# A change to a kernel

A Trainium2 kernel in raw Bass. Each change is traced through the code before it is run; then its result is given, and at the end why.

## The inputs

The reference program's inputs, by name, type and shape:

~~~text
x: float32 [3125, 256]
src: int32 [103125]
dst: int32 [103125]
L0_gnn_Wq: float32 [256, 256]
L0_gnn_Wk: float32 [256, 256]
L0_gnn_Wv: float32 [256, 256]
L0_gnn_ln_g: float32 [256]
L0_gnn_ln_b: float32 [256]
L0_gnn_W1: float32 [256, 1024]
L0_gnn_b1: float32 [1024]
L0_gnn_alpha: float32 [1024]
L0_gnn_W2: float32 [1024, 256]
L0_gnn_b2: float32 [256]
L0_mix_Wqkv: float32 [768, 256]
L0_mix_bqkv: float32 [768]
L0_mix_Wproj: float32 [256, 256]
L0_mix_bproj: float32 [256]
L0_mix_temperature: float32 [1, 8, 1, 1]
L0_ffn_Wr: float32 [256, 8]
L0_ffn_br: float32 [8]
L0_ffn_ln_g: float32 [8, 256]
L0_ffn_ln_b: float32 [8, 256]
L0_ffn_W1: float32 [8, 256, 1024]
L0_ffn_b1: float32 [8, 1024]
L0_ffn_W2: float32 [8, 1024, 256]
L0_ffn_b2: float32 [8, 256]
~~~

## The kernel

This version passes the check below. Parts that the changes do not touch are left out, as marked.

~~~python
from contextlib import ExitStack
import numpy as np
import concourse.bass as bass
from concourse import mybir
F32 = mybir.dt.float32
BF16 = mybir.dt.bfloat16
I32 = mybir.dt.int32
ALU = mybir.AluOpType
ACT = mybir.ActivationFunctionType
AX = mybir.AxisListType
ds = bass.ds
N = 3125
F = 256
FC = F // 128
TP = 125
NT = N // TP
# ... lines 17 to 19 left out
HM = 8
DM = F // HM
NPAIR = DM * (DM - 1) // 2
PB = 124
NPB = NPAIR // PB
V1 = DM + 1
# ... lines 26 to 53 left out
HW = HM // 2 * V1
FD = HG * (DG + 1)
FAR = 60000.0
NEX = 8
# ... lines 58 to 68 left out
SCALE = float(DM) ** 0.25
# ... lines 70 to 75 left out
    def __init__(self, eng, sem, base=0):
        self.eng, self.sem, self.base, self.n = eng, sem, base, 0
# ... lines 78 to 94 left out
def wait(eng, sem, value):
    if not isinstance(value, int) or value > 0:
        eng.wait_ge(sem, value)
# ... lines 98 to 107 left out
        for sem in self.held:
            self.nc.gpsimd.sem_clear(sem)
            self.nc.release_semaphore(sem)
    def sb(self, name, shape, dt=F32):
        return self.stack.enter_context(self.nc.sbuf_tensor(name, list(shape), dt))
    def ps(self, name, shape, dt=F32):
        return self.stack.enter_context(self.nc.psum_tensor(name, list(shape), dt))
    def sem(self, name):
        self.held.append(self.nc.alloc_semaphore(name))
        return self.held[-1]
# ... lines 118 to 160 left out
        before, last_tile = s.sb("before", [NT, TILES]), s.sb("last_tile", [NT, 3])
# ... lines 162 to 558 left out
        act.activation(self.parts[u % 2][:, :, 1, :], self.heads(self.rest[u % 2][:, :]), ACT.Copy).then_inc(self.middle, 1)
    def dve_last(self, dve, u):
        dve.wait_ge(self.middle, u + 1)
        dve.tensor_tensor(self.parts[u % 2][:, :, 2, :], self.heads(self.rest[u % 2][:, :]), self.parts[u % 2][:, :, 1, :],
                          ALU.subtract).then_inc(self.split, 1)
    def pe_turn(self, pe, u, identb):
        pe.wait_ge(self.split, u + 1)
        wait(pe, self.ready, u)
        for h in range(HM):
            mm = pe.transpose(self.turn_ps[:, h, 0:TP], self.parts[u % 2][:, h, :, :].rearrange("p a d -> p (a d)"),
                              identb[0:TP, 0:TP])
        return mm
    def act_turn_out(self, act, u):
        act.wait_ge(self.turned, u + 1)
        act.activation(self.turned_parts[u % 2][:, :, 0:TP], self.turn_ps[:, :, 0:TP], ACT.Copy).then_inc(self.ready, 1)
def load_step(eng, table, s, most):
    return eng.value_load(table[0:1, ds(s, 1)], min_val=0, max_val=most)
def micro_steps_of(i):
    out = []
    if i < COEF_MICRO:
        out += [("k prep", *divmod(i, 9))] if i < 9 * NT else []
        out += [("k", *divmod(i - LEAD, 9))] if i >= LEAD else []
        return out
    if i < COEF_MICRO + KEEP + HM + 2:
        out.append(("coef", 0, i - COEF_MICRO - KEEP))
    i -= Q_MICRO
    if 0 <= i <= 9 * NT:
        out.append(("q prep", *divmod(i, 9)))
    if LEAD <= i < LEAD + 9 * NT:
        out.append(("q", *divmod(i - LEAD, 9)))
    elif i >= LEAD + 9 * NT:
        out.append(("end", 0, i - LEAD - 9 * NT))
    return out
def micros(n, c):
    i = 4 * n + c
    return range(i + i // EXTRA, i + 1 + (i + 1) // EXTRA)
def stage_edges_and_mix(nc, a, t):
    x = t.mix
    with Memory(nc) as s:
        ring = t.ring
        blocks, NBUF, IOTAS = x.blocks, AHEAD + 1, 7 + 2 * G
        q_win = [s.sb(f"q_win{i}", [128, G, F]) for i in range(2)]
        later = [s.sb(f"later{i}", [128, G, 128], BF16) for i in range(2)]
        place = s.sb("place", [128, G, 128], BF16)
        beside = s.sb("beside", [128, 128], BF16)
        off_one, off_row = s.sb("off_one", [1, 128], BF16), s.sb("off_row", [1, G, 128], BF16)
        less_place = s.sb("less_place", [128, G, TILES])
        spread = [s.sb(f"spread{i}", [128, G, 128]) for i in range(AHEAD + 1)]
        idx = [s.sb(f"idx{i}", [128, G, L], I32) for i in range(6)]
        score = s.sb("score", [128, L, G, HG])
        own = s.sb("own", [128, L, G * HG])
        less = [s.sb(f"less{i}", [128, L, G, HG]) for i in range(2)]
        val = [s.sb(f"val{i}", [128, G, L, HG, DG + 1]) for i in range(2)]
        part = [s.sb(f"part{i}", [128, G, FD]) for i in range(2)]
        xn_flat, taken = t.xn_buf[:, :, :].rearrange("p t f -> p (t f)"), [9 * F]
        def spare(parts, *shape):
            at, size = taken[0], int(np.prod(shape))
            taken[0] += size
            flat = xn_flat[0:parts, at:at + size]
            names = "abc"[:len(shape)]
            return flat if len(shape) == 1 else flat.rearrange(f"p ({' '.join(names)}) -> p {' '.join(names)}", **dict(zip(names[1:], shape[1:])))
        kv = [spare(TP, 2 * F) for j in range(2)]
        qT = [spare(128, 2, FC, TP) for j in range(2)]
# ... lines 622 to 633 stand in the diff
        tile_banks = [s.ps(f"tile_bank{i}", [128, 512]) for i in range(2)]
        bank_t = s.ps("bank_t", [128, 512])
        turn_ps = bank_t[0:3 * DM, :].bitcast(BF16).rearrange("p (h n) -> p h n", h=HM)
        bank_f, bank_g, bank_l, bank_o, bank_f2 = (s.ps(n, [128, 512]) for n in ("bank_f", "bank_g", "bank_l", "bank_o", "bank_f2"))
        q_ps = [b[:, 0:F] for b in tile_banks]
        where_ps = tile_banks[0][:, F:F + G * T3C].rearrange("p (g c) -> p g c", g=G)
        w_ps = tile_banks[0][:, F + 128:F + 128 + L * HG].rearrange("p (s h) -> p s h", h=HG)
        local_ps = tile_banks[1][:, F:2 * F].rearrange("p (g r) -> p g r", g=G)
        kf_ps = [b[0:TP, 0:NPAIR] for b in (bank_f, bank_f2)]
        gT_ps = [b[:, 0:NPAIR] for b in (bank_g, bank_o)]
        pair_sum_ps = [b[0:PB, :].rearrange("p (b h d) -> p h b d", h=HM // 2, b=NPB) for b in (bank_g, bank_o)]
        pair_sum = [kv[i][0:PB, :].rearrange("p (h b d) -> p h b d", h=HM // 2, b=NPB) for i in range(2)]
# ... lines 646 to 652 stand in the diff
        rs_ps = [b[0:PB, 0:NPB * V1].rearrange("p (b e) -> p b e", b=NPB) for b in (bank_f, bank_f2)]
        m_ps = bank_g[:, 0:2 * V1].rearrange("p (a e) -> p a e", a=2)
        qf_ps = [b[0:PB, 0:NPB * TP].rearrange("p (b n) -> p b n", b=NPB) for b in (bank_f, bank_f2)]
        y_banks = (bank_g, bank_o)
        y_ps, norm_ps = ([b[:, at:at + FC * TP].rearrange("p (k n) -> p k n", k=FC) for b in y_banks] for at in (0, FC * TP))
        qT_ps = bank_l[:, 0:FC * TP].rearrange("p (k n) -> p k n", k=FC)
        out_ps = bank_l[0:TP, FC * TP:FC * TP + F]
        blocks_in, q_in, landed, part_out = (x.blocks_in, s.sems("q_win_in", 2), s.gather_sems("landed", 8),
                                             s.sems("part_out", 2))
        compared, found, idx_ready, where_read, local_found, gap_ready, spread_ready, places, w_ready = (
            s.sem("e_" + n) for n in ("compared", "found", "idx", "where_read", "local_found", "gap", "spread_read", "places", "w_ps"))
        q_ready, q_read, reduced = (s.sems("e_" + n, G) for n in ("q", "q_read", "reduced"))
        scored, top_ready, less_ready, exp_ready, val_ready, act_val_ready, folded, folding, carrier = (
            s.sem("e_" + n) for n in ("scored", "top", "less", "exp", "val", "act_val", "folded", "folding", "carrier"))
        level_split, level_in = s.sem("level_split"), s.sem("level_in")
        c_in, x_in, added, iotas = x.c_in, s.sems("q_x_in", 2), s.sem("added"), s.sem("iotas")
        late_ready, late_read = s.sem("late_ready"), s.sem("late_read")
# ... lines 670 to 677 stand in the diff
        q_ = Unit(s, "mq", scratch, turn_ps, lambda eng, u: eng.wait_ge(late_read, 2 * NT), lambda u: t.x_all[:, u, :], SCALE * SCALE,
                  x.q_factor[:, :])
        block = s.block()
        @block.gpsimd
        def _(pool):
            for n in range(TILES):
                pool.wait_ge(idx_ready, n + 1)
                for g in range(G):
                    wait(pool, (val_ready, act_val_ready)[g], n - RING + 1)
                    pool.sem_inc(carrier, 1)
                    for e in range(L):
                        pool.indirect_dma_start(out=ring[:, n % RING, g * L + e, :], out_offset=None, in_=t.kv_tab,
                                                in_offset=bass.IndirectOffsetOnAxis(ap=idx[n % 6][:, g, e:e + 1], axis=0)
                                                ).then_inc(landed[n % RING * 2 + g], 16)
        @block.sync
        def _(sp):
            def next_blocks(n):
                wait(sp, found, n - NBUF + 1)
                load_blocks(sp, t, n, blocks_in[n % NBUF])
            def load_q(n):
                for g in range(G):
                    wait(sp, q_ready[g], n - 1)
                for g in range(G):
                    first = load_step(sp, t.first_node, g * TILES + n, N - 1)
                    sp.dma_start(q_win[n % 2][:, g, :], t.q_tab[ds(first, 128), :]).then_inc(q_in[n % 2], 16)
            def load_x(u):
                wait(sp, added, u - 1)
                sp.dma_start(x_tile[u % 2][:, :], a["x"][u * TP:(u + 1) * TP, :]).then_inc(x_in[u % 2], 16)
            for n in range(2):
                load_q(n)
            for n in range(NBUF, AHEAD + 3):
                next_blocks(n)
            for n in range(TILES):
                if n + AHEAD + 3 < TILES:
                    next_blocks(n + AHEAD + 3)
                if n + 2 < TILES:
                    load_q(n + 2)
                for c in range(4):
                    for i in micros(n, c):
                        for kind, u, k in micro_steps_of(i):
                            if kind == "q prep" and k == 8:
                                load_x(u)
            for j in range(2):
                sp.wait_ge(part_out[j], 16 * len(range(j, TILES, 2)))
        @block.vector
        def _(dve):
            def compare(n):
                if n < NBUF:
                    dve.wait_ge(x.first_in[n], G * 32)
                else:
                    dve.wait_ge(blocks_in[n % NBUF], G * 32 * (n // NBUF))
                wait(dve, local_found, n - 1)
                dve.scalar_tensor_tensor(later[n % 2][:, :, :], place[:, :, :], float(128 * G * n),
                                         bcast(blocks[n % NBUF][:, :, 2 * T3C:].bitcast(F32), 128, G, 128), ALU.add, ALU.is_ge
                                         ).then_inc(compared, 1)
            def times_q(n, g):
                dve.wait_ge(landed[n % RING * 2 + g], 16 * L * (n // RING + 1))
                dve.wait_ge(q_ready[g], n + 1)
                if g == 0:
                    wait(dve, w_ready, n)
                else:
                    dve.wait_ge(gap_ready, min(n + AHEAD, TILES))
# ... lines 740 to 821 left out
            def coef(h):
                if h == -1:
                    dve.wait_ge(g_turned, 3)
                    for half in range(2):
                        coef_order(dve.tensor_copy(x.g_acc[:, 4 * half:4 * half + 4, :, 1:V1].rearrange("p h b e -> p b h e"),
                                                   turned_ps[half].rearrange("p b (h e) -> p b h e", e=DM)))
                    for half in range(2):
                        coef_order(dve.tensor_tensor(pair_sum[half], pair_sum_ps[half],
                                                     bcast(x.pairT[:, :, :].unsqueeze(1), PB, HM // 2, NPB, DM), ALU.mult))
                        coef_order(dve.tensor_reduce(x.g_acc[:, 4 * half:4 * half + 4, :, 0], pair_sum[half], AX.X, ALU.add))
                    dve.sem_inc(g_read, 1)
                elif 0 <= h < HM:
                    dve.wait_ge(rs_ready, h + 1)
                    coef_order(dve.tensor_tensor(x.g_acc[:, h, :, :], x.g_acc[:, h, :, :], rs_ps[h % 2], ALU.subtract))
                    dve.tensor_scalar(x.g_acc[:, h, :, :], x.g_acc[:, h, :, :], 0.25, None, ALU.mult).then_inc(m_half, 1)
                elif h == HM + 1:
                    dve.wait_ge(m_ready, HM)
                    for h in range(HM):
                        at, half, own = slice(32 * (h % 4), 32 * (h % 4) + 32), h // 4, h % 4
                        for kind, (to, cols) in enumerate(((x.coef_v, slice(1, V1)), (x.coef_n, slice(0, 1)))):
                            mine = slice(own * V1 + cols.start, own * V1 + cols.stop)
                            square, linear, m = (x.slv_acc[at, 0, half, mine], x.slv_acc[at, 1, half, mine], m_ps[at, half, cols])
# ... lines 844 to 846 left out
                            dve.scalar_tensor_tensor(to[at, 0, half, col, :], square, 0.5, m, ALU.mult, ALU.subtract)
                            dve.tensor_scalar(to[at, 1, half, col, :], linear, SCALE ** 2, None, ALU.mult)
                    last = x.slv_acc[0:1, 2, :, :].rearrange("p a (h e) -> p a h e", h=HM // 2)
                    for half in range(2):
                        dve.tensor_scalar(level[:, 0, half, :, :], last[:, half, :, 1:V1], SCALE ** 4, None, ALU.mult)
                        for own in (0, 2):
                            to = level[:, 1, half, 2 - own:4 - own, :]
                            coef_order(dve.tensor_scalar(to, bcast(last[:, half, own:own + 2, 0:1], 1, 2, DM), SCALE ** 4, None, ALU.mult))
# ... lines 855 to 859 left out
                    sums = x.g_acc[:, :, :, :].rearrange("p h b e -> p (h b) e")
                    dve.tensor_copy(x.g_norm[:, :, :, :].rearrange("p h b e -> p (h b) e"), bcast(sums[:, :, 0:1], PB, HM * NPB, DM)
                                    ).then_inc(coef_ready, 1)
            def divide(u):
                dve.wait_ge(inv_ready, u + 1)
                dve.tensor_tensor(yT[u % 2], y_ps[u % 2], inv[:, :, :], ALU.mult).then_inc(y_ready, 1)
            def add_bias(u):
                dve.wait_ge(out_ready, u + 1)
                wait(dve, added, u)
                dve.tensor_tensor(biased, out_ps, x.proj_bias[:, :], ALU.add).then_inc(biased_ready, 1)
            def onto_x(u):
                dve.wait_ge(x_in[u % 2], 16 * (u // 2 + 1))
                dve.wait_ge(biased_ready, u + 1)
                dve.tensor_tensor(t.x_all[:, u, :], x_tile[u % 2], biased, ALU.add).then_inc(added, 1)
            def mix_step(i, stretch):
                for kind, u, k in micro_steps_of(i):
                    if kind in ("k prep", "q prep"):
                        (unit_first, unit_then, unit_last)[stretch](q_ if kind == "q prep" else k_, u, k)
# ... lines 878 to 906 left out
            for j in range(2):
                dve.memset(v1[j][:, :, 0:1], 1.0 / N)
# ... lines 909 to 940 left out
                mix(n, 1, 0)
                if now:
                    add_up(n, 0)
                mix(n, 1, 1)
                if now:
                    add_up(n, 1)
                mix(n, 1, 2)
                mix(n, 2, 0)
                if now:
                    keep_own(n)
                if n + AHEAD + 1 < TILES:
                    compare(n + AHEAD + 1)
                if now:
                    top(n)
                mix(n, 2, 1)
                if now:
                    less_top(n)
                mix(n, 2, 2)
                mix(n, 3, 0)
                if old:
                    fold(n - 1)
                mix(n, 3, 1)
                if old:
                    fold_on(n - 1)
                mix(n, 3, 2)
        @block.scalar
        def _(act):
            act.preload_act_table_set("natural_log_exp_and_others")
            def settle_rows(n):
                act.wait_ge(found, n + 1)
                act.activation(idx[n % 6][:, :, :], where_ps[:, :, 0:L], ACT.Copy).then_inc(idx_ready, 1)
                for g in range(G):
                    one = act.activation(t.marks[:, n + 1, :, g], where_ps[:, g, L:], ACT.Abs, bias=less_place[:, g, n:n + 1])
                one.then_inc(where_read, 1)
            def settle_nodes(n):
                act.wait_ge(local_found, n + 1)
                act.activation(spread[n % NBUF][:, :, :], local_ps, ACT.Abs, bias=t.pcol[:, :]).then_inc(gap_ready, 1)
                act.wait_ge(gap_ready, n + 1)
                act.activation(spread[n % NBUF][:, :, :], spread[n % NBUF][:, :, :], ACT.Relu, scale=-1.0, bias=t.ones[:, 0:1]).then_inc(spread_ready, 1)
            def exps(n):
                act.wait_ge(less_ready, n + 1)
                act.wait_ge(q_ready[0], min(n + 2, TILES))
                wait(act, val_ready, n)
                act.activation(w_ps, less[n % 2][:, :, 0, :], ACT.Exp, scale=1.0 / float(F) ** 0.5).then_inc(w_ready, 1)
                wait(act, folded, n - 1)
                act.activation(val[n % 2][:, :, :, :, DG], less[n % 2][:, :, :, :].rearrange("p s g h -> p g s h"), ACT.Exp,
                               scale=1.0 / float(F) ** 0.5).then_inc(exp_ready, 1)
            def weigh_slot(n, e):
                act.wait_ge(exp_ready, n + 1)
                act.wait_ge(landed[n % RING * 2 + 1], 16 * L * (n // RING + 1))
                for h in range(HG):
                    one = act.activation(val[n % 2][:, 1, e, h, 0:DG], ring[:, n % RING, L + e, F + h * DG:F + (h + 1) * DG], ACT.Copy,
                                         scale=val[n % 2][:, 1, e, h, DG:])
                if e == L - 1:
                    one.then_inc(act_val_ready, 1)
            def keep_part(n):
                act.wait_ge(folded, n + 1)
                act.dma_start(t.parts[n * 128:(n + 1) * 128, :], part[n % 2][:, :, :].rearrange("p g f -> p (g f)")
                              ).then_inc(part_out[n % 2], 16)
            def unit_steps(unit, u, k):
                if u < NT and k == 1:
                    unit.act_root(act, u)
# ... lines 1003 to 1008 stand in the diff
                    if unit is k_:
                        act.activation(ksq[u % 2][:, :], k_.unit[u % 2][:, :], ACT.Square).then_inc(ksq_ready, 1)
                elif u < NT and k == 5:
                    unit.act_middle(act, u)
                elif k == 8 and unit is k_:
                    unit.act_turn_out(act, u)
                elif k == 0 and unit is q_ and u > 0:
                    unit.act_turn_out(act, u - 1)
                    act.activation(qT[(u - 1) % 2][:, 0, :, :], qT_ps, ACT.Square)
                    act.activation(qT[(u - 1) % 2][:, 1, :, :], qT_ps, ACT.Copy).then_inc(qT_ready, 1)
            def mix_first(i):
# ... lines 1020 to 1026 stand in the diff
                        for to, sums in zip(kept, gT_ps):
                            act.activation(to, sums, ACT.Copy).then_inc(g_kept, 1)
                        for own in range(HM // 2):
                            at = slice(32 * own, 32 * own + 32)
# ... lines 1031 to 1043 stand in the diff
                act.wait_ge(log_ready, 2 * u + 2)
                act.activation(inv[:, :, :], inv[:, :, :], ACT.Exp, scale=-1.0).then_inc(inv_ready, 1)
            def mix_last(i):
                for kind, u, k in micro_steps_of(i):
                    if kind in ("k prep", "q prep"):
                        unit_steps(q_ if kind == "q prep" else k_, u, k)
                    elif kind == "q" and k == 0 and u > 0:
                        invert(u - 1)
                    elif kind == "end" and k == 0:
                        invert(NT - 1)
            act.wait_ge(places, 2)
            for n in range(AHEAD):
                settle_rows(n)
                settle_nodes(n)
            for n in range(TILES + 2):
                for c in range(4):
                    *whole, last = micros(n, c)
                    for i in whole:
                        mix_first(i)
                        mix_last(i)
                    mix_first(last)
                    if c == 2 and n + AHEAD < TILES:
                        settle_rows(n + AHEAD)
                    if c == 0 and n > 1:
                        keep_part(n - 2)
                    if c == 3 and n < TILES:
                        exps(n)
                    mix_last(last)
                    if c == 3 and n + AHEAD < TILES:
                        settle_nodes(n + AHEAD)
                    if c == 3 and n < TILES:
                        weigh_slot(n, 0)
                    elif c < 3 and 0 < n <= TILES:
                        weigh_slot(n - 1, 1 + c)
            for j in range(2):
                act.wait_ge(part_out[j], 16 * len(range(j, TILES, 2)))
        @block.tensor
        def _(pe):
            def find_rows(n):
                pe.wait_ge(compared, n + 1)
                wait(pe, where_read, n)
                for g in range(G):
                    for part_of in (slice(0, T3C), slice(T3C, 2 * T3C)):
                        mm = pe.matmul(where_ps[:, g, :], later[n % 2][:, g, :], blocks[n % NBUF][:, g, part_of], start=(part_of.start == 0),
                                       stop=(part_of.start > 0))
                mm.then_inc(found, 1)
            def find_nodes(n):
                wait(pe, gap_ready, n)
                pe.matmul(local_ps, beside[:, :], later[n % 2][:, :, :], start=True, stop=False)
                pe.matmul(local_ps, off_one[:, :], off_row[:, :, :], start=False, stop=True).then_inc(local_found, 1)
            def q_of_rows(n, g):
                pe.wait_ge(q_in[n % 2], G * 16 * (n // 2 + 1))
                pe.wait_ge(spread_ready, n + 1)
                wait(pe, q_read[g], n)
                if g == 0:
                    wait(pe, val_ready, n - 1)
                pe.matmul(q_ps[g], spread[n % NBUF][:, g, :], q_win[n % 2][:, g, :], start=True, stop=True).then_inc(q_ready[g], 1)
            def late(u, kind):
                wait(pe, late_read, u * 2 + kind)
                cols = slice(0, 2 * F) if kind == 0 else slice(2 * F, 3 * F)
                for b in range(FC):
                    mm = pe.matmul(late_ps[:, 0:cols.stop - cols.start], t.xnT[:, u, b * TP:(b + 1) * TP], t.w_late[:, b, cols],
                                   start=(b == 0), stop=(b == FC - 1))
                mm.then_inc(late_ready, 1)
            def sums(u, kind):
                if kind < 2:
                    parts = 1 if kind == 0 else 128
                    for half in range(2):
                        lhsT = t.ones[0:TP, 0:1] if kind == 0 else ksq[u % 2][:, half * 128:(half + 1) * 128]
                        mm = pe.matmul(slv_ps[0:parts, half, :], lhsT, v1[u % 2][:, 4 * half:4 * half + 4, :].rearrange("p h e -> p (h e)"),
                                       start=True, stop=True)
                else:
                    half = kind - 2
                    unit = k_.unit[u % 2][:, half * 128:(half + 1) * 128]
                    pe.matmul(both_ps[:, 0:HW], unit, v1[u % 2][:, 4 * half:4 * half + 4, :].rearrange("p h e -> p (h e)"), start=True, stop=True)
                    mm = pe.matmul(both_ps[:, HW:], unit, unit, start=True, stop=True)
                mm.then_inc(slv_ready, 1)
            def k_pairs(u, k):
                if k == 0:
                    pe.wait_ge(k_.ready, u + 1)
                    pe.wait_ge(ksq_ready, u + 1)
                    pe.wait_ge(v1_ready, u + 1)
                if k < HM:
                    wait(pe, kphi_ready, u * HM + k - 1)
                    pe.matmul(kf_ps[k % 2], k_.turned_parts[u % 2][:, k, 0:TP], x.pair3[:, :], start=True, stop=True).then_inc(kf_ready, 1)
            def k_last(u, k):
                if k in (0, 2, 6, 7):
                    kind = (0, 2, 6, 7).index(k)
                    if kind == 2 and u + 1 < NT:
                        pe.wait_ge(k_.ready, u + 2)
                    wait(pe, slv_read, u * 4 + kind)
                    sums(u, kind)
                if k > 0:
                    h = k - 1
# ... lines 1138 to 1144 stand in the diff
                    late(u + 1, k // 3)
                elif k == 7:
                    wait(pe, slv_read, 4 * (u - 1) + 2)
                    k_.pe_turn(pe, u, t.identb).then_inc(k_.turned, 1)
            def coef(h):
                if h == 1 - KEEP:
                    wait(pe, late_read, 2 * NT)
                    for i in range(2):
                        pe.wait_ge(g_kept, i + 1)
                        for b in range(NPB):
                            mm = pe.transpose(turned_ps[i][:, b, :], kept[i][:, b * PB:(b + 1) * PB], t.ident[:, :])
                        mm.then_inc(g_turned, 1)
                    pe.wait_ge(g_kept, 2 + HM // 2)
                    for half in range(2):
                        for b in range(NPB):
                            mm = pe.matmul(pair_sum_ps[half][:, :, b, :], x.pair4[:, b * PB:(b + 1) * PB],
                                           gram[:, half, :].rearrange("p (h d) -> p h d", h=HM // 2), start=True, stop=True)
                    mm.then_inc(g_turned, 1)
                elif 0 <= h < HM:
                    at, cols = slice(32 * (h % 4), 32 * (h % 4) + 32), slice((h % 4) * V1, (h % 4 + 1) * V1)
                    if h == 0:
                        pe.wait_ge(slv_read, 4 * NT)
                        pe.wait_ge(g_read, 1)
                    else:
                        pe.wait_ge(m_half, h)
                    for b in range(NPB):
                        mm = pe.matmul(rs_ps[h % 2][:, b, :], x.pair4[at, b * PB:(b + 1) * PB], x.slv_acc[at, 0, h // 4, cols],
                                       start=True, stop=True)
                    mm.then_inc(rs_ready, 1)
                if 0 < h <= HM:
                    h -= 1
                    pe.wait_ge(m_half, h + 1)
                    at = slice(32 * (h % 4), 32 * (h % 4) + 32)
                    for b in range(NPB):
                        mm = pe.matmul(m_ps[at, h // 4, :], x.pairT[:, b, :], x.g_acc[:, h, b, :], start=(b == 0), stop=(b == NPB - 1))
                    mm.then_inc(m_ready, 1)
            def turn(u):
                wait(pe, biased_ready, u - 1)
                for b in range(FC):
                    pe.transpose(qT_ps[:, b, :], q_.unit[u % 2][:, b * 128:(b + 1) * 128], t.ident[0:TP, 0:TP])
                q_.pe_turn(pe, u, t.identb).then_inc(q_.turned, 1)
            def project(u):
                pe.wait_ge(y_ready, u + 1)
                wait(pe, biased_ready, u)
                for b in range(FC):
                    mm = pe.matmul(out_ps, yT[u % 2][:, b, :], t.wproj[:, b, :], start=(b == 0), stop=(b == FC - 1))
                mm.then_inc(out_ready, 1)
            def q_pairs(u, k):
                if k == 0:
                    pe.wait_ge(qT_ready, u + 1)
                    pe.wait_ge(coef_ready, 1)
                if k < HM:
                    wait(pe, qphi_ready, u * HM + k - 1)
                    for b in range(NPB):
                        mm = pe.matmul(qf_ps[k % 2][:, b, :], x.pair3[:, b * PB:(b + 1) * PB], q_.turned_parts[u % 2][:, k, 0:TP],
                                       start=True, stop=True)
                    mm.then_inc(qf_ready, 1)
            def q_last(u, k):
                if k == 1:
                    wait(pe, y_ready, u - 1)
                    pe.wait_ge(level_in, 3 * 16)
                    pe.wait_ge(fixed, 2)
                    pe.matmul(y_banks[u % 2][:, 0:4 * TP], x.level_3[:, :], x.level_at[:, :], start=True, stop=False, skip_group_check=True)
                    for to, coef in ((y_ps[u % 2], x.coef_v), (norm_ps[u % 2], x.coef_n)):
                        for half in range(2):
                            for kind in range(2):
                                pe.matmul(to[:, half, :], coef[:, kind, half, :, :].rearrange("p h d -> p (h d)"), qT[u % 2][:, kind, half, :],
                                          start=False, stop=False, skip_group_check=True)
                if k > 0:
                    h = k - 1
# ... lines 1215 to 1226 stand in the diff
                for kind, u, k in micro_steps_of(i):
                    if kind == "coef":
                        coef(k)
            def mix_last(i):
                for kind, u, k in micro_steps_of(i):
                    if kind == "k prep":
                        k_prep(u, k)
                    elif kind == "k":
                        k_last(u, k)
                    elif kind == "q prep" and k == 8:
                        turn(u)
                    elif kind == "q":
# ... lines 1239 to 1245 stand in the diff
                        q_pairs(u, k)
            pe.wait_ge(iotas, IOTAS)
            for n in range(AHEAD):
                find_rows(n)
                find_nodes(n)
            pe.wait_ge(fixed, 2)
            for sums_ps in gT_ps:
                pe.matmul(sums_ps, beside[0:1, :], x.pair3[0:1, :], start=True, stop=False, skip_group_check=True)
            for kind in range(2):
                late(0, kind)
            pe.wait_ge(where_read, AHEAD)
            pe.wait_ge(gap_ready, AHEAD)
            for g in range(G):
                q_of_rows(0, g)
            for n in range(TILES + 1):
                for c in range(4):
                    *whole, last = micros(n, c)
                    for i in whole:
                        mix_first(i)
                        mix_last(i)
                    mix_first(last)
                    if c == 1 and n + 1 < TILES:
                        q_of_rows(n + 1, 0)
                    if c == 1 and n + AHEAD < TILES:
                        find_rows(n + AHEAD)
                    if c == 2 and n + 1 < TILES:
                        q_of_rows(n + 1, 1)
                    if c == 2 and n + AHEAD < TILES:
                        find_nodes(n + AHEAD)
                    mix_last(last)
def stage_merge(nc, a, t):
    MR = 8
    RUN = 6
    R = 128 * G
    with Memory(nc) as s:
        n_rows = s.sb("n_rows", [TILES, R + 2])
        pen = s.sb("pen", [TILES, R + 1])
        m = s.sb("m_rows", [TILES, HG, R])
        run = s.sb("run", [TILES, HG, R])
        ends = s.sb("ends", [TILES, 4, HG])
        same = s.sb("m_same", [TILES, 2])
        edge_rows, carry, start = s.sb("edge_rows", [HG, 4, TILES]), s.sb("carry", [HG, 2, TILES + 1]), s.sb("start", [TILES, 2, HG])
        steps = s.sb("m_steps", [1, 2, N_STEPS])
        chosen = s.sb("chosen", [TILES, N_STEPS])
        local = s.sb("local", [128, G, N_STEPS])
        weights = s.sb("m_weights", [128, N_STEPS, G * HG])
        nought = s.sb("nought", [TP, 1])
        loaded = t.ring[:, :, :, :].rearrange("p r s f -> p (r s f)")[:, 0:MR * G * FD].rearrange("p (n g f) -> p n g f", n=MR, g=G)
        POOL_HEADS = 5
        scaled = [s.sb(f"scaled{i}", [128, G * HG, DG + 1]) for i in range(3)]
        hot = [s.sb(f"hot{i}", [128, G, TP]) for i in range(4)]
        n_ps, start_ps, w_ps = (s.ps(n, [128, 512]) for n in ("n_ps", "start_ps", "w_ps"))
        m_ps = [s.ps(f"m_rows_ps{g}", [128, 512]) for g in range(G)]
        end_ps, w_banks = w_ps, (w_ps, *m_ps)
        step_ps = [s.ps(f"step_ps{i}", [TP, 512]) for i in range(3)]
        tile_ps = n_ps[0:TILES, 320:320 + N_STEPS]
        local_ps = start_ps[:, 16:16 + G * N_STEPS].rearrange("p (g n) -> p g n", g=G)
        m_turned, n_turned, ends_ready, ends_turned, carry_ready, start_ready, less_ready, exp_ready, w_turned, w_ready, order_sem = (
            s.sem("m_" + n) for n in ("m_turned", "n_turned", "ends", "ends_turned", "carry", "start", "less", "exp", "w_turned", "w",
                                      "order"))
        load_in, pool_scaled, act_scaled, hot_ready, step_ready, step_read, cleared, steps_ready, chosen_ready, nought_ready = (
            s.sems("load_in", MR), s.sem("pool_scaled"), s.sem("act_scaled"), s.sem("hot"), s.sem("step"), s.sem("step_read"),
# ... lines 1308 to 1488 left out
def ffn_memory(m, t):
    f = Shared()
    spare = t.ring[:, :, :, :].rearrange("p r s f -> p (r s f)").rearrange("p (s j f) -> p s j f", j=4, f=F)
    f.w1 = spare[:, 8:10, :, :].rearrange("p s j f -> p (s j f)").rearrange("p (k n) -> p k n", k=FC)
    f.w2 = spare[:, 10:12, :, :].rearrange("p s j f -> p (s j) f")
# ... lines 1494 to 1498 left out
def stage_graph_ffn(nc, a, t, out):
    with Memory(nc) as s:
        spare = t.ring[:, :, :, :].rearrange("p r s f -> p (r s f)").rearrange("p (s j f) -> p s j f", j=4, f=F)
# ... lines 1502 to 1509 left out
        s0 = [spare[0:TP, 14, i, :] for i in range(4)] + [spare[0:TP, 13, 2, :]]
        r1 = [spare[0:TP, 15, i, :] for i in range(4)] + [spare[0:TP, 13, 3, :]]
        hid = [spare[:, i, :, :].rearrange("p j f -> p (j f)")[:, 0:HB * TP].rearrange("p (b n) -> p b n", b=HB) for i in range(U)]
        branch = [spare[0:TP, U + i // 4, i % 4, :] for i in range(U)]
        scaled1, plus, scaled2 = (spare[0:TP, U + 1, i, :] for i in (1, 2, 3))
        fin = spare[0:TP, U + 2, 0, :]
        r1T, zT = (spare[:, U + 2, i, 0:FC * TP].rearrange("p (k n) -> p k n", k=FC) for i in (1, 2))
# ... lines 1517 to 1522 left out
        y_ps, logit_ps = s.ps("gy_ps", [TP, F]), s.ps("logit_ps", [TP, NEX])
# ... lines 1524 to 1529 left out
        r1_turned, r1T_ready, h_ready, biased, y_ready, z_turned, zT_ready, logit_ready = (
            s.sem("g_" + n) for n in ("r1_turned", "r1T", "h", "biased", "y", "z_turned", "zT", "logit"))
# ... lines 1532 to 1550 left out
        def _(dve):
# ... lines 1552 to 1564 left out
            def body(at):
                norm, end, ffn, make, route = at(2), at(-2), at(0), at(-4), at(-5)
                after, weigh, residual, join_x = at(-1), at(5), at(3), at(-3)
                if ffn:
                    u, j, _ = ffn
                    dve.wait_ge(biased, u + 1)
# ... lines 1571 to 1613 left out
                if after:
                    u, j, _ = after
                    dve.wait_ge(y_ready, u + 1)
                    dve.tensor_tensor(plus[:, :], y_ps[:, :], b2[:, :], ALU.add).then_inc(plus_ready, 1)
# ... lines 1618 to 1667 left out
        def _(act):
# ... lines 1669 to 1674 left out
            def body(at):
# ... lines 1676 to 1686 left out
                if at(1):
# ... lines 1688 to 1692 left out
                    one.then_inc(biased, 1)
# ... lines 1694 to 1703 left out
        def _(pe):
# ... lines 1705 to 1708 left out
            def body(at):
# ... lines 1710 to 1716 left out
                if at(1):
                    u, j, _ = at(1)
                    pe.wait_ge(r1T_ready, u + 1)
                    wait(pe, biased, psum_turn(u, j))
# ... lines 1721 to 1739 left out
                if at(0):
# ... lines 1741 to 1743 left out
                    for b in range(HB):
                        mm = pe.matmul(y_ps[:, :], hid[j][:, b, :], w2[:, b, :], start=(b == 0), stop=(b == HB - 1))
                    mm.then_inc(y_ready, 1)
# ... lines 1747 to 1754 left out
def stage_experts(nc, a, t, out):
    with Memory(nc) as m:
# ... lines 1757 to 1922 left out
        with Memory(nc) as s:
# ... lines 1924 to 1932 left out
            y_ps = [s.ps(f"e_yps{i}", [128, 512]) for i in range(2)]
            x_in, y_out = s.gather_sems("e_x_in", XB), s.gather_sems("e_y_out", 1)[0]
            y_weighted, carrier, w_have = s.sem("e_y_weighted"), s.sem("e_carrier"), s.sem("e_w_have")
            small_ready, turned, xT_ready, h_ready, h_read, y_ready, y_read, now1_ready, now2_ready = (
# ... lines 1937 to 1983 left out
            def _(dve):
# ... lines 1985 to 1996 left out
                def body(n, j, i):
# ... lines 1998 to 2001 left out
                    dve.wait_ge(y_ready, n + 1)
                    dve.tensor_tensor(y[:, :], y_ps[j % 2][:, 0:F], small[j][:, HB + 2 * FC:SW], ALU.add).then_inc(y_read, 1)
# ... lines 2004 to 2010 left out
            def _(act):
                act.preload_act_table(ACT.Gelu)
                def second(n, j, i):
                    ex = act.value_load(tile_ex[0:1, ds(n, 1)], min_val=0, max_val=NEX - 1)
                    act.wait_ge(w_have, ex + 1)
                    wait(act, y_ready, n - 1)
# ... lines 2017 to 2036 left out
            def _(pe):
# ... lines 2038 to 2051 left out
                def body(n, j, i):
# ... lines 2053 to 2058 left out
                    for b in range(HB):
                        if b % 2 == 0:
                            pe.wait_ge(h_read, n * PAIRS + b // 2 + 1)
                        mm = pe.matmul(y_ps[j % 2][:, 0:F], hT[j % 2][:, b, :], now2[j % 2][:, b, :], start=(b == 0), stop=(b == HB - 1))
                    mm.then_inc(y_ready, 1)
# ... lines 2064 to 2067 left out
def mix_memory(m):
    x = Shared()
    x.pair3 = m.sb("pair3", [3 * DM, NPAIR], BF16)
    x.pair4 = m.sb("pair4", [128, NPAIR])
    x.pairT = m.sb("pairT", [PB, NPB, DM])
    x.g_acc = m.sb("g_acc", [PB, HM, NPB, V1])
    x.slv_acc = m.sb("slv_acc", [128, 3, 2, HW])
    x.coef_v, x.coef_n = (m.sb(n, [128, 2, 2, HM // 2, DM]) for n in ("coef_v", "coef_n"))
    x.g_norm = m.sb("g_norm", [PB, HM, NPB, DM])
# ... lines 2077 to 2092 left out
        return nc.dram_tensor(name, shape, dt, kind="Internal").ap()
# ... lines 2094 to 2134 left out
def constants():
    f32 = np.float32
    i, j = np.triu_indices(DM, 1)
    pair = np.zeros((DM, NPAIR), f32)
    pair[i, np.arange(NPAIR)] = 1
    pair[j, np.arange(NPAIR)] = 1
# ... lines 2141 to 2146 left out
    return {
# ... lines 2148 to 2154 left out
        "c_pairT": np.ascontiguousarray(pair.T.reshape(NPB, PB, DM).transpose(1, 0, 2)),
# ... lines 2156 to 2170 left out
~~~

## The check

Each version is built for the chip and then run in the instruction-level simulator with its race detector on. The run must end, and the outputs must be finite and agree with the reference within bounds. A version can fail by a data race, a semaphore race, a deadlock, NaN or inf, wrong values, a read of memory that it has not written, or a refusal by the build. The simulator fills memory that was never written with NaN and refuses most reads of bytes that still belong to an earlier tile.

## Change 1, to the kernel above

~~~diff
--- before.py
+++ after.py
@@ -622,12 +622,12 @@
         yT = [spare(128, FC, TP) for j in range(2)]
         biased = spare(TP, F)
         x_tile = [spare(TP, F) for j in range(2)]
-        ksq = [s.sb(f"ksq{j}", [TP, F]) for j in range(2)]
+        ksq = [s.sb("ksq0", [TP, F])[:, :], spare(TP, F)]
         level_flat = kv[0][0:1, :]
         level = level_flat.rearrange("p (w a h d) -> p w a h d", w=2, a=2, h=HM // 2)
         level_row = [ap.bitcast(BF16) for ap in (kv[1][0:1, 0:F], kv[1][0:1, F:2 * F], ksq[0][0:1, :])]
         v1 = [s.sb(f"v1{j}", [TP, HM, V1]) for j in range(2)]
-        phi = [s.sb("phi0", [128, NPB * TP])[:, :], spare(128, NPB * TP)]
+        phi = [s.sb("phi0", [128, NPB * TP])[:, :], spare(128, NPB * TP), s.sb("phi2", [128, NPB * TP])[:, :]]
         phi_k = [p[0:TP, 0:NPAIR] for p in phi]
         phi_q = [p[0:PB, :].rearrange("p (b n) -> p b n", b=NPB) for p in phi]
         inv = s.sb("y_inv", [128, FC, TP])
@@ -646,7 +646,7 @@
         slv_ps = bank_t[:, 0:2 * HW].rearrange("p (a e) -> p a e", a=2)
         both_ps = bank_t[:, 0:HW + 128]
         gram_sum = qT[0].rearrange("p a k n -> p (a k n)")[:, 0:2 * 128].rearrange("p (a n) -> p a n", a=2)
-        kept = [p[:, 0:NPAIR] for p in phi]
+        kept = [p[:, 0:NPAIR] for p in phi[0:2]]
         gram = qT[1].rearrange("p a k n -> p (a k n)")[:, 0:2 * 128].rearrange("p (a n) -> p a n", a=2)
         turned_ps = [b[0:PB, :].rearrange("p (b m) -> p b m", b=NPB) for b in (bank_f, bank_l)]
         late_ps = bank_l[0:TP, :]
@@ -670,8 +670,8 @@
         ksq_ready, v1_ready, kf_ready, kphi_ready, g_ready, g_kept, g_turned, g_read, slv_ready, slv_read, fixed = (
             s.sem("k_" + n) for n in ("sq", "v1", "f", "phi", "g", "g_kept", "g_turned", "g_read", "slv", "slv_read", "fixed"))
         rs_ready, m_half, m_ready, c_order, coef_ready = (s.sem(n) for n in ("rs_ready", "m_half", "m_ready", "coef_order", "coef_ready"))
-        qT_ready, qf_ready, qphi_ready, y_summed, log_ready, inv_ready, y_ready, out_ready, biased_ready = (
-            s.sem("q_" + n) for n in ("T2", "f", "phi", "sum", "log", "inv", "y", "out", "biased"))
+        qT_ready, qf_ready, qphi_ready, phi_used, log_ready, inv_ready, y_ready, out_ready, biased_ready = (
+            s.sem("q_" + n) for n in ("T2", "f", "phi", "phi_used", "log", "inv", "y", "out", "biased"))
         scratch = Unit.scratch(s)
         k_ = Unit(s, "mk", scratch, turn_ps, lambda eng, u: eng.wait_ge(late_read, u * 2 + 1), lambda u: kv[u % 2][:, 0:F], 1.0,
                   x.k_factor[:, :])
@@ -1003,6 +1003,7 @@
                 elif u < NT and k == 3:
                     if unit is k_:
                         act.wait_ge(late_read, u * 2 + 1)
+                        wait(act, g_ready, (u - 1) * HM)
                         act.activation(v1[u % 2][:, :, 1:V1], kv[u % 2][:, F:2 * F].rearrange("p (h d) -> p h d", h=HM),
                                        ACT.Copy, scale=1.0 / N).then_inc(v1_ready, 1)
                     unit.act_round(act, u)
@@ -1020,7 +1021,8 @@
                 for kind, u, k in micro_steps_of(i):
                     if kind == "k" and k < HM:
                         act.wait_ge(kf_ready, u * HM + k + 1)
-                        act.activation(phi_k[k % 2], kf_ps[k % 2], ACT.Square).then_inc(kphi_ready, 1)
+                        wait(act, g_ready, u * HM + k - 2)
+                        act.activation(phi_k[(u * HM + k) % 3], kf_ps[k % 2], ACT.Square).then_inc(kphi_ready, 1)
                     elif kind == "coef" and k == -KEEP:
                         act.wait_ge(g_ready, NT * HM)
                         act.wait_ge(slv_read, 4 * NT)
@@ -1031,13 +1033,14 @@
                             act.activation(gram[at, :, at], gram_sum[at, :, at], ACT.Copy, scale=1.0 / N).then_inc(g_kept, 1)
                     elif kind == "q" and k < HM:
                         act.wait_ge(qf_ready, u * HM + k + 1)
-                        act.activation(phi_q[k % 2], qf_ps[k % 2], ACT.Square).then_inc(qphi_ready, 1)
+                        wait(act, phi_used, u * HM + k - 2)
+                        act.activation(phi_q[(u * HM + k) % 3], qf_ps[k % 2], ACT.Square).then_inc(qphi_ready, 1)
                     elif kind == "q prep" and u == 1 and k == 2:
                         act.wait_ge(level_split, 1)
                         for i in range(3):
                             act.dma_start(x.level_3[4 * i:4 * i + 4, :], level_row[i].rearrange("p (j n) -> p j n", j=4)).then_inc(level_in, 16)
             def invert(u):
-                act.wait_ge(y_summed, u + 1)
+                act.wait_ge(phi_used, (u + 1) * HM)
                 wait(act, y_ready, u)
                 for to, of in ((slice(0, 64), slice(64, 128)), (slice(64, 128), slice(0, 64))):
                     act.activation(inv[to, :, :], norm_ps[u % 2][of, :, :], ACT.Ln).then_inc(log_ready, 1)
@@ -1138,7 +1141,7 @@
                     pe.wait_ge(kphi_ready, u * HM + h + 1)
                     half, own = divmod(h, 4)
                     at = slice(32 * own, 32 * own + 32)
-                    pe.matmul(gT_ps[half][at, :], v1[u % 2][:, h, 1:V1], phi_k[h % 2], start=False, stop=(u == NT - 1),
+                    pe.matmul(gT_ps[half][at, :], v1[u % 2][:, h, 1:V1], phi_k[(u * HM + h) % 3], start=False, stop=(u == NT - 1),
                               skip_group_check=True).then_inc(g_ready, 1)
             def k_prep(u, k):
                 if k in (2, 5) and u + 1 < NT:
@@ -1215,12 +1218,11 @@
                     at, beyond = (slice(32 * own, 32 * own + 32) for own in (h % 4, (h + 2) % 4))
                     pe.wait_ge(qphi_ready, u * HM + h + 1)
                     for b in range(NPB):
-                        pe.matmul(y_ps[u % 2][at, h // 4, :], x.g_acc[:, h, b, 1:V1], phi_q[h % 2][:, b, :], start=False,
+                        pe.matmul(y_ps[u % 2][at, h // 4, :], x.g_acc[:, h, b, 1:V1], phi_q[(u * HM + h) % 3][:, b, :], start=False,
                                   stop=(b == NPB - 1), skip_group_check=True)
-                        mm = pe.matmul(norm_ps[u % 2][beyond, h // 4, :], x.g_norm[:, h, b, :], phi_q[h % 2][:, b, :], start=False,
+                        mm = pe.matmul(norm_ps[u % 2][beyond, h // 4, :], x.g_norm[:, h, b, :], phi_q[(u * HM + h) % 3][:, b, :], start=False,
                                        stop=(b == NPB - 1), skip_group_check=True)
-                    if h == HM - 1:
-                        mm.then_inc(y_summed, 1)
+                    mm.then_inc(phi_used, 1)
                 if k == 2 and u > 0:
                     project(u - 1)
             def mix_first(i):
@@ -1239,7 +1241,7 @@
                         q_last(u, k)
                     elif kind == "end" and k == 2:
                         project(NT - 1)
-                for kind, u, k in micro_steps_of(i + 1):
+                for kind, u, k in micro_steps_of(i + 2):
                     if kind == "k":
                         k_pairs(u, k)
                     elif kind == "q":
~~~

### Trace

1. The hunks, in order.
 - 622: `ksq[1]` moves from its own SBUF tensor to `spare(TP, F)`. `phi` gains a third buffer, `phi2`, and `phi[1]` shifts by 256 elements within `xn_flat`.
 - 646: `kept` uses `phi[0:2]` only.
 - 670: semaphore `y_summed` is replaced by `phi_used`.
 - 1003: ACT gains `wait(act, g_ready, (u - 1) * HM)` before writing `v1[u % 2]`.
 - 1020 and 1031: ACT writes `phi_k` and `phi_q` at index `(u * HM + k) % 3`, with new waits on `g_ready` and `phi_used`. `invert` waits on `phi_used`.
 - 1138 and 1215: PE reads phi modulo 3. `phi_used` rises once per head.
 - 1239: PE issues `k_pairs` and `q_pairs` for `i + 2`, not `i + 1`.

2. Does `spare` still fit? F=256, NPB*TP=500 and FC*TP=250. From 9*256=2304 the sizes are kv 1024, qT 1000, yT 500, biased 256, x_tile 512, ksq 256 and phi 500, which total 6352 elements. The shape of `t.xn_buf` is left out. A buffer of NT tiles of F would hold 25*256=6400, which would leave room, but that size is not printed. SBUF itself changes by +2000 bytes for `phi2` and -1024 for `ksq1`, a net +976 per partition. No total can be formed.

3. Are the new operands legal and named correctly? `ksq[0]` is now an access pattern rather than a handle. Its uses, `ksq[u % 2][:, :]`, `ksq[0][0:1, :]` and the half slices, all slice an access pattern. `phi_k[2]` is [125, 496] and `phi_q[2]` is [124, 4, 125], the shapes of their siblings. `zip(kept, gT_ps)` still pairs two with two. All printed uses of `y_summed` are gone. ACT writes each phi buffer before PE reads it, through `kphi_ready` or `qphi_ready`.

4. Phi reuse in the k part. Let m = u*8+k. ACT waits `g_ready >= m - 2`, so items 0 to m-3 have been consumed, and buffer m%3 was last held by item m-3. At m=0,1,2 there is no wait and the buffers are fresh. At m=3 the value 1 means item 0 is read. At m=199 the value 197 covers item 196. Across a unit edge, m=8 goes to buffer 2 after item 5. PE reads `(u*HM+h)%3`, the same number. The increment is attached to the reading matmul, so it is a completion signal.

5. Phi reuse in the q part. `phi_used` rises on the last norm matmul of head h. The Trainium skill, on TensorE, says matmuls start and complete in program order, so all eight reads of that head are covered. At m=0 `phi_q[0]` overlaps `kept[0]`, which the coef transposes read. ACT first waits `qf_ready >= 1`; that pair matmul follows `pe.wait_ge(coef_ready, 1)` and the transposes in PE order. `phi[2]` was last read by a gT matmul, and ACT passed `g_ready >= NT*HM`. Ordered.

6. `invert(u)` waits `(u+1)*HM`, the eighth head of u. The old `y_summed` was on that same matmul. Nothing is weakened.

7. Which orders rested on pairs being issued after the previous unit's last gT matmul? Before, `k_pairs(u+1,0)` followed `k_last(u,8)`. Now it is issued at step k=7, ahead of the head-7 matmul. ACT rewrites `v1[u%2]` for u; the readers are the sums and gT matmuls of u-2. The new `g_ready >= (u-1)*8` covers all heads of u-2, and the sums at k=6,7 precede head 7 in PE order. The `ksq[u%2]` write comes later on ACT behind the same wait, and its reader is sums kind 1. For u=0 and 1 no wait is needed. This closes what the shift opened.

8. PSUM reuse of `kf_ps`, banks f and f2. The pair for k waits `kphi_ready >= u*8+k-1`, so item k-2 has been squared, the former owner of bank k%2. HM is even, so parity holds across units. PE writing one bank while ACT reads the other is no collision. `qf_ps` follows the same count. At the switch, `rs_ps` in those banks is read by DVE before `coef_ready`, which `q_pairs(0,0)` awaits.

9. Bank l holds `qT_ps` and `out_ps`. Does a projection slip between `turn(u)` and the `qT_ready` wait? LEAD is left out, but `k_last` at k=6 waits `k_.ready >= u+2`. The turn for u+1 sits at micro 9u+16, so LEAD+6 >= 16 and LEAD >= 10. `pe_turn(u+1)` needs sums kind 1 of u, at micro LEAD+9u+2, issued earlier, so LEAD <= 13. `project(u-2)` is at LEAD+9u-7, at most 9u+6, before `turn(u)` at 9u+8. `project(u-1)` is at LEAD+9u+2, after `q_pairs(u,0)` at LEAD+9u-2. No overlap arises.

10. Does the earlier issue deadlock in k? `k_pairs(u,0)` sits at PE micro LEAD+9u-2 >= 9u+8, after `pe_turn(u)` at 9u+7. It waits for ACT's turn-out at micro 9u+8. Before that, ACT may need `settle_rows` (found, issued by PE at c==1 before `mix_last`) or `exps` (`q_ready[0]`, also c==1); both are already issued. A middle trip: PE at k=3 waits `kphi_ready >= u*8+4` for the pair of 5, that is item 3, squared in ACT's `mix_first` of the same micro. Its pair was issued two micros earlier, and its `g_ready` need of u*8+1 was met at step 1.

11. The new v1 wait: ACT at 9u+3 needs PE micro LEAD+9u-10, at most 9u+3. PE there waits on kphi of u-2, items ACT squared earlier, and its pair step needs no later ACT step. No cycle.

12. q start: `q_pairs(u,0)` at Q+LEAD+9u-2 >= Q+9u+8 follows `turn(u)` within `mix_last`, and `qT_ready` comes from ACT at Q+9u+9, which needs only issued work. `coef_ready` needs PE's `coef(HM)`, at micro COEF_MICRO+KEEP+8 in `mix_first`. Q_MICRO is left out. If q begins no earlier than the coef range ends, the pair is issued at COEF_MICRO+KEEP+8 or later, after that `mix_first`. A one-micro-earlier constant would hang, but nothing printed shows it.

13. First and last trips: LEAD >= 10, so starting at i+2=2 skips no pair. The final q pairs only move earlier.

14. `turned_parts[u%2]` and `qT[u%2]`: turn-out of u waits `turned`, and PE's turn follows all pairs and `q_last` reads of u-2. The shift only moves those reads earlier.

15. Weighing: no fault is found. The riskiest access is ACT's `v1[u % 2]` write against the late head-7 matmul, closed by `wait(act, g_ready, (u - 1) * HM)`. Remaining doubt lies in the unseen Q_MICRO, the `xn_buf` size and the SBUF total. The forecast is a pass.

Verdict before the run: it passes the check (chance of passing: 80 in 100).

### Result

The version passed the check. It also gave the right result on a Trainium2 chip.

## Why change 1 passed

A near version failed with a data race:

~~~text
RaceCondition: Single-core race (core 0)
WRITE(v10) without proper synchronization with prior op READ(v10) which is PE instruction #297, but this WRITE is only synchronized with PE instructions through #294.
Prior Instruction I-24939 :  PE Matmult wait:S[k_phi]>=8 out=[dt.float32@bank_o_set+49152:[[512, 32], [1, 496]]] in=[dt.float32@xn_buf_set+5852:[[6400, 125], [1, 496]], dt.float32@v10_set+232:[[264, 125], [1, 32]]] start_tensor_calc=False stop_tensor_calc=False tile_size=(128, 32) tile_position=(0, 96)  update:S[k_g]++1
[cut]
~~~

From that version to this one:

~~~diff
--- before.py
+++ after.py
@@ -1004,4 +1004,5 @@
                     if unit is k_:
                         act.wait_ge(late_read, u * 2 + 1)
+                        wait(act, g_ready, (u - 1) * HM)
                         act.activation(v1[u % 2][:, :, 1:V1], kv[u % 2][:, F:2 * F].rearrange("p (h d) -> p h d", h=HM),
                                        ACT.Copy, scale=1.0 / N).then_inc(v1_ready, 1)
~~~

The delicate point is `v1[u % 2]`. PE now issues pairs for `micro_steps_of(i + 2)`, so `k_pairs(u + 1, 0)` goes out at k = 7, after head 6 and ahead of head 7 of u, which `k_last` issues at k = 8. With `i + 1`, that pair followed head 7. ACT's `kf_ready` wait for the pair's square then also showed head 7 complete, since matmuls complete in program order (the Trainium skill, TensorE).

The near version already has the shift and lacks only `wait(act, g_ready, (u - 1) * HM)`. Its message names a read of `v10` at offset 232 = 7 * 33 + 1, under `wait:S[k_phi]>=8`, at `tile_position=(0, 96)`: head 7 of u = 0. The cut leaves the writer unprinted, but the one line that differs stands directly before ACT's `v1` write and first waits at u = 2, so the unordered writer is ACT's `v1[0]` write for u = 2. The phi wait does not cover it: squaring item 8 asks only for `g_ready` >= 6.

With the line, u = 2 waits for 8, the increment that this matmul itself carries as `update:S[k_g]++1`. In general (u - 1) * 8 covers every head of u - 2. The rule is the simulator's, as its message states it: a write must be synchronized with the prior read.

The trace in hindsight. The forecast was right, and for the real cause: step 7 found the lost order and the line that restores it, and step 15 named the same access.

Step 14 is false in "The shift only moves those reads earlier": those reads include `q_last`, which still runs for step i; only `k_pairs` and `q_pairs` moved. Its conclusion stands.

Step 2 left the `xn_buf` size open. The message prints a row of 6400, and its phi offset 5852 equals 6352 - 500, so the sum 6352 fits. The pass settles the SBUF total and, for this program, the `Q_MICRO` doubt of step 12. Steps 9 and 12 rested on left-out constants: step 9 bounded `LEAD` to 10 to 13 from printed waits, while step 12 was conditional.

To carry over. When a change issues a later unit's matmuls ahead of an earlier unit's last read, check which buffer rewrites were ordered only through those matmuls' semaphore, and whether each now waits on the count of the reads themselves.
